# A change to a kernel

A Trainium2 kernel in raw Bass. Each change is traced through the code before it is run; then its result is given, and at the end why.

## The inputs

From the reference program:

~~~python
kernel_name = 'mk_decoder_preln_d1_seqx_r4_3c2e36'
~~~

The reference program's inputs, by name, type and shape:

~~~text
x: float32 [8, 256, 512]
ctx_2048: float32 [8, 256, 512]
mask_BxSx4224_bf0: bool [8, 256, 1056]
L0_attn_w_qkv: float32 [512, 1536]
L0_attn_w_out: float32 [512, 512]
L0_xattn_wq: float32 [512, 512]
L0_xattn_wk: float32 [512, 512]
L0_xattn_wv: float32 [512, 512]
L0_xattn_wo: float32 [512, 512]
L0_ffn_wg: float32 [512, 8]
L0_ffn_W: float32 [8, 512, 512]
L0_ffn_b: float32 [8, 512]
~~~

## The kernel

This version passes the check below. Parts that the changes do not touch are left out, as marked.

~~~python
from contextlib import ExitStack
import concourse.bass as bass
from concourse import mybir
F32 = mybir.dt.float32
F32R = mybir.dt.float32r
BF16 = mybir.dt.bfloat16
I32 = mybir.dt.int32
U32 = mybir.dt.uint32
ALU = mybir.AluOpType
ACT = mybir.ActivationFunctionType
AX = mybir.AxisListType
P = 128
B, S, D = 8, 256, 512
DC = D // P
TB = S // P
NT = B * TB
H, HD = 16, 32
HG = P // HD
G = H // HG
E = 8
STAGED = 3
# ... lines 22 to 24 left out
def free_ap(ap, offset, dims):
    return bass.AP(tensor=ap.tensor, offset=ap.offset + offset, ap=[list(ap.ap[0])] + dims)
# ... lines 27 to 32 left out
def three_pass(pe_matmul, out, lhs, rhs, first=True, last=True):
    (lh, ll), (rh, rl) = lhs, rhs
    steps = [(a, b) for a, b in zip(lh, rh)] + [(a, b) for a, b in zip(lh, rl)] + [(a, b) for a, b in zip(ll, rh)]
# ... lines 36 to 38 left out
def self_attention(nc, ident, x, w_qkv, w_out, x1, xin, xr, x1_out, x1_last_out, x1_first_in, stage, stage_in, next_weights):
    scale = float(HD) ** -0.5
    GH = G // 2
    HEAD_IN = 16 * 3
    NPROB, NPT = 4, 4
    STRIP = 352
    V_AT = {0: 0, 3: 128, 1: 192, 2: 288}
    with ExitStack() as cx:
        sb = lambda n, s, d=F32: cx.enter_context(nc.sbuf_tensor(n, s, d))
        ps = lambda n, s: cx.enter_context(nc.psum_tensor(n, s, F32))
        sem = lambda n: cx.enter_context(nc.semaphore(n))
# ... lines 50 to 74 left out
        consts, tick, tick_sp = sem("a_consts"), sem("a_tick"), sem("a_tick_sp")
        w_split_hi, w_split, wo_split = sem("w_split_hi"), sem("w_split"), sem("wo_split")
        ln_dve, ln_rstd, xn_ready = sem("a_ln_dve"), sem("a_ln_rstd"), sem("a_xn_ready")
        job_done, job_hi, job_ev = sem("a_job_done"), sem("a_job_hi"), sem("a_job_ev")
        stacked = [[sem(f"stacked_{half}_{j}") for j in range(HG)] for half in range(2)]
        s_done, mx_done, ex_done = sem("s_done"), sem("mx_done"), sem("ex_done")
# ... lines 81 to 84 left out
        SLOTS = {0: ["q3"], 2: ["k3"], 4: ["w0"], 5: ["w1", "X0"], 6: ["X1"], 7: ["y0"], 8: ["y1"], 9: ["q0"], 10: ["k0"],
                 11: ["q1", "k1"], 12: ["u0"], 13: ["u1"], 14: ["q2"], 15: ["k2"]}
        OWN, LATE = ("q3", "k3", "w0", "w1"), ("y0", "y1")
        ORDER = [j for s in sorted(SLOTS) for j in SLOTS[s]]
        PROLOGUE = ["X0", "X1", "q0", "k0", "q1", "k1", "q2", "k2", "u0", "u1"]
# ... lines 90 to 92 left out
        T_LAG, LO_LAG, RINV_LAG, AV_LAG, R_LAG, ON_LAG, OT_LAG = 2, 3, 3, 4, 5, 6, 7
        LO_JOB_LAG = 1
# ... lines 95 to 102 left out
        def number(j, n):
# ... lines 104 to 110 left out
        def hi_at(j, n):
            if isinstance(n, int) and n < 0:
                return PROLOGUE.index(j)
            order = [i for i in ORDER if has(i, n) and i not in LATE]
            return len(PROLOGUE) + n * HI_JOBS + order.index(j)
        def bank(j, n):
            return job_ps[(job_at(j, n) if isinstance(n, int) else len(PROLOGUE) - len(LATE) + number(j, n)) % 2]
# ... lines 118 to 152 left out
        def parts_of(j, n):
# ... lines 154 to 157 left out
            if j[0] in "uw":
                first = 0 if j[0] == "u" else GH * STRIP
# ... lines 160 to 166 left out
            at = lambda part: qk[:, i // GH, w + part, i % GH, :]
# ... lines 168 to 206 left out
        def _(pool):
# ... lines 208 to 211 left out
            nc.gpsimd.affine_select(out=ident[:], in_=ident[:], compare_op=ALU.not_equal, fill=1.0, base=0,
                                    pattern=[[-1, P]], channel_multiplier=1).then_inc(consts, 1)
            nc.gpsimd.affine_select(out=mask[:, P:], in_=mask[:, P:], compare_op=ALU.is_ge, fill=NEG, base=0,
                                    pattern=[[-1, P]], channel_multiplier=1).then_inc(consts, 1)
# ... lines 216 to 246 left out
        CONSTS = 9
        @block.scalar
        def _(act):
# ... lines 250 to 270 left out
            def slot(n, h):
                e = head_at(h, 0, n)
                if e is not None:
                    g, j = divmod(e, HG)
                    act.wait_ge(mx_done, n * H + h + 1)
                    for q, cols in ((0, slice(0, P)), (1, slice(P, 3 * P))):
                        a = nc.scalar.activation(prob[:, e % NPROB, cols], prob[:, e % NPROB, cols], ACT.Exp, scale=-1.0,
                                                 bias=nmax[:, e, q:q + 1], accum_out=rsum[:, g, q, j:j + 1])
# ... lines 279 to 307 left out
        def _(pe):
# ... lines 309 to 322 left out
            def slot(n, h):
# ... lines 324 to 343 left out
                if a is not None:
# ... lines 345 to 353 left out
                    at = g * STRIP + V_AT[j] - HD * j
# ... lines 355 to 379 left out
        def _(dve):
# ... lines 381 to 416 left out
            def slot(n, h):
                before = h - LO_JOB_LAG
# ... lines 419 to 450 left out
                if g is not None:
                    dve.wait_ge(ot_hi_done, groups_before(h, OT_LAG, n) + 1)
                    nc.vector.tensor_tensor(ot_lo[:, g, :], o_sb, ot_hi[:, g, :].bitcast(F32),
                                            ALU.subtract).then_inc(ot_done, 1)
                g = group_at(h, RINV_LAG, n)
                if g is not None:
                    before = groups_before(h, RINV_LAG, n)
                    dve.wait_ge(ex_done, before * HG + HG)
                    nc.vector.reciprocal(rinv8[:, g, :, :], rsum[:, g, :, :]).then_inc(rinv8_done, 1)
                    dve.wait_ge(rinv8_done, before + 1)
                    wait(dve, ot_done, before)
# ... lines 462 to 468 left out
            for h in range(H):
                slot(0, h)
            with dve.Fori(1, B - 1) as n:
                for h in range(H):
                    slot(n, h)
            for h in range(H):
# ... lines 475 to 481 stand in the diff
    KC = KEYS // P
    with ExitStack() as cx:
        sb = lambda n, s, d=F32: cx.enter_context(nc.sbuf_tensor("b_" + n, s, d))
        sem = lambda n: cx.enter_context(nc.semaphore("b_" + n))
        raw = stage + [sb("raw_o", [P, DC, D])]
        wt_hi = {n: sb(f"w{n}t_hi", [P, DC, D], F32R) for n in "qkvo"}
        wt_lo = {n: sb(f"w{n}t_lo", [P, DC, D], F32R) for n in "qkvo"}
        wg_sb = sb("wg", [P, DC, E])
# ... lines 490 to 492 left out
        xt_hi, xt_lo = sb("xt_hi", [P, DC, S], F32R), sb("xt_lo", [P, DC, S], F32R)
        qt_hi, qt_lo = sb("qt_hi", [P, DC, S], F32R), sb("qt_lo", [P, DC, S], F32R)
        kt_hi, kt_lo = sb("kt_hi", [P, DC, KEYS], F32R), sb("kt_lo", [P, DC, KEYS], F32R)
        v_hi, v_lo = sb("v_hi", [P, KC, D], F32R), sb("v_lo", [P, KC, D], F32R)
        smax, nmax, rsum, rinv = sb("smax", [P, TB]), sb("nmax", [P, TB]), sb("rsum", [P, TB]), sb("rinv", [P, TB])
        prob = sb("prob", [P, TB, KEYS])
# ... lines 499 to 509 stand in the diff
        c_hi, c_split = sem("c_hi"), sem("c_split")
        max_done, mx_done, ex_done, rinv_done = sem("max_done"), sem("mx_done"), sem("ex_done"), sem("rinv_done")
        ORDER = ("X0 X1 s0 s1 C0 C1 q0 q1 p0 p1 q2 q3 o0 o1 o2 o3 k0 y0 y1 k1 k2 k3 v0 Y0 Y1 v1 l0 l1").split()
        FRONT = "XCqkv"
        LAST = [j for j in ORDER if j[0] not in FRONT]
        PROLOGUE = ("wq0 wq1 wq2 wq3 wk0 wk1 X0 X1 wk2 wk3 q0 q1 C0 C1 q2 q3 wv0 wv1 k0 k1 wv2 wv3 k2 k3 wo0 v0 wo1 v1 "
# ... lines 516 to 518 left out
        def order(n):
            return ORDER if not isinstance(n, int) or n < B - 1 else LAST
        def count(j, n, kind):
            if isinstance(n, int) and n < 0:
                return kind(PROLOGUE).index(j)
            return len(kind(PROLOGUE)) + n * len(kind(ORDER)) + kind(order(n)).index(j)
# ... lines 525 to 530 stand in the diff
            return ring[(len(PROLOGUE) + order(n).index(j)) % RING]
        assert len(ORDER) % RING == 0
        def parts_of(j, n):
            b, i = bank(j, n), int(j[-1])
            toks = slice(i * P, (i + 1) * P)
            chunked = b[:, :].rearrange("p (c n) -> p c n", c=DC)
            return {"w": lambda: (wt_hi[j[1]][:, i, :], wt_lo[j[1]][:, i, :], b[:, :]),
# ... lines 538 to 540 left out
                    "k": lambda: (kt_hi[:, i, S:], kt_lo[:, i, S:], b[:, 0:S]),
                    "v": lambda: (v_hi[:, TB + i, :], v_lo[:, TB + i, :], b[:, :]),
                    "p": lambda: (pt_hi[:, 2 * i:2 * i + 2, :], pt_lo[:, 2 * i:2 * i + 2, :],
                                  b[:, :].rearrange("p (c n) -> p c n", c=2)),
                    "o": lambda: (ot_hi[:, i, :], ot_lo[:, i, :], b[:, 0:S])}[j[0]]()
        block = cx.enter_context(nc.Block())
        @block.sync
# ... lines 548 to 553 stand in the diff
            sp.wait_ge(x1_last_out, 16)
            sp.dma_start(xr[:], batch_rows(x1, 0)).then_inc(xr_in, 16)
            sp.dma_start(wg_sb[:], chunks(wg)).then_inc(wg_in, 16)
            sp.wait_ge(xn_ready, TB)
            sp.dma_start(xin[:], batch_rows(x1, 1)).then_inc(x_in, 16)
            sp.wait_ge(c_split, 1)
            sp.wait_ge(job_done, done_at("C1", -1))
            sp.dma_start(cin[:], batch_rows(ctx, 1)).then_inc(c_in, 16)
            for i, n in enumerate("qkv"):
                sp.wait_ge(job_done, done_at(f"w{n}3", -1))
                sp.dma_start(stage[i][:], w[i].rearrange("(c p) h -> p c h", p=P)).then_inc(expert_in[i], 16)
            def batch(n, more, load):
                if load:
                    sp.wait_ge(xn_ready, (n + 2) * TB)
                    sp.dma_start(xin[:], batch_rows(x1, n + 2)).then_inc(x_in, 16)
                    sp.wait_ge(c_split, n + 2)
                    sp.wait_ge(job_done, done_at("C1", n))
                    sp.dma_start(cin[:], batch_rows(ctx, n + 2)).then_inc(c_in, 16)
                sp.wait_ge(job_ev, ev_at("y1", n))
                sp.dma_start(batch_rows(x2n[:, 0:D], n), x2_sb[:]).then_inc(x2_out, 16)
                if more:
                    sp.dma_start(xr[:], batch_rows(x1, n + 1)).then_inc(xr_in, 16)
                sp.wait_ge(xn3_ready, (n + 1) * TB)
                sp.dma_start(batch_rows(x2n[:, D:], n), xn3_sb[:]).then_inc(xn3_out, 16)
# ... lines 578 to 583 left out
        def _(pool):
            nc.gpsimd.memset(expo[:], -0.5).then_inc(consts, 1)
            pool.wait_ge(consts, 1)
            def rstd_ln2(k):
                pool.wait_ge(ln_dve, k * 5 + 5)
                nc.gpsimd.tensor_tensor(rstd[:, 0, :], veps[:, 0, :], expo[:], ALU.pow).then_inc(ln_rstd, 1)
# ... lines 590 to 602 stand in the diff
                act.wait_ge(job_done, done_at(j, n))
                hi, _, src = parts_of(j, n)
                nc.scalar.copy(hi, src).then_inc(job_hi, 1)
# ... lines 606 to 612 left out
            def batch(n):
                for j in order(n):
                    if j[0] == "s":
                        q = int(j[1])
                        act.wait_ge(mx_done, n * TB + q + 1)
                        nc.scalar.activation(prob[:, q, :], bank(j, n)[:, :], ACT.Exp, scale=scale,
# ... lines 619 to 624 stand in the diff
            with act.Fori(1, B - 1) as n:
                batch(n)
            batch(B - 1)
        @block.tensor
        def _(pe):
            def wait_bank(j, n):
                if isinstance(n, int) and n < 0:
                    before, of = PROLOGUE.index(j) - RING, -1
# ... lines 633 to 635 left out
                else:
                    before = order(n).index(j) - RING
# ... lines 638 to 643 left out
                if last[0] == "s":
                    pe.wait_ge(ex_done, of * TB + int(last[1]) + 1)
                else:
                    pe.wait_ge(job_ev, ev_at(last, of))
            def job(j, n):
# ... lines 649 to 688 left out
                elif j[0] == "p":
                    pe.wait_ge(ex_done, (n + 1) * TB)
# ... lines 691 to 694 left out
                elif j[0] == "o":
                    if i == 0:
                        pe.wait_ge(job_ev, ev_at("p1", n))
# ... lines 698 to 702 left out
                elif j[0] == "y":
                    if i == 0:
                        pe.wait_ge(job_ev, ev_at("o3", n))
# ... lines 706 to 708 left out
                else:
                    if i == 0:
                        pe.wait_ge(job_ev, ev_at("Y1", n))
                    for c in chunks:
                        m = nc.tensor.matmul(b[:, 0:E], xt3[:, c, toks], wg_sb[:, c, :], start=c == 0, stop=c == DC - 1)
                m.then_inc(job_done, 1)
# ... lines 715 to 723 stand in the diff
            batch(B - 1)
        @block.vector
        def _(dve):
            def norm_stats(which, k, src, done):
                for t in range(TB):
                    nc.vector.bn_stats(stats[:, which, t, :], src[:, t, :]).then_inc(done, 1)
                for t in range(TB):
                    dve.wait_ge(done, k * 5 + 1 + t)
                    dve.sem_inc(tick, 1)
                    nc.vector.bn_aggr(mv[:, which, t, :], stats[:, which, t, :]).then_inc(done, 1)
                dve.wait_ge(done, k * 5 + 4)
                nc.vector.tensor_scalar(veps[:, which, :], mv[:, which, :, 1], EPS, None, ALU.add).then_inc(done, 1)
            def norm_apply(which, dst, src, ready):
                for t in range(TB):
                    nc.vector.tensor_scalar(dst[:, t, :], src[:, t, :], mv[:, which, t, 0:1], rstd[:, which, t:t + 1],
                                            ALU.subtract, ALU.mult).then_inc(ready, 1)
            def ln2_stats(k):
                if isinstance(k, int) and k == 0:
                    dve.wait_ge(x1_first_in, 16)
                else:
                    dve.wait_ge(x_in, k * 16)
                dve.sem_inc(tick, 1)
# ... lines 746 to 769 left out
            def batch(n):
                for j in order(n):
                    if j[0] == "s":
                        q = int(j[1])
                        dve.wait_ge(job_done, done_at(j, n))
                        dve.sem_inc(tick, 1)
                        nc.vector.tensor_reduce(smax[:, q:q + 1], bank(j, n)[:, :], AX.X, ALU.max).then_inc(max_done, 1)
# ... lines 777 to 779 left out
                    elif j[0] == "y":
# ... lines 781 to 786 left out
                        nc.vector.scalar_tensor_tensor(x2_sb[:, i, :], bank(j, n)[:, :], rinv[:, i:i + 1], xr[:, i, :],
                                                       ALU.mult, ALU.add).then_inc(job_ev, 1)
                    elif j[0] == "Y":
                        dve.wait_ge(job_done, done_at(j, n))
                        nc.vector.tensor_copy(xt3[:, :, int(j[1]) * P:(int(j[1]) + 1) * P],
# ... lines 792 to 801 stand in the diff
                        nc.vector.reciprocal(rinv[:], rsum[:]).then_inc(rinv_done, 1)
                    if j == "y1":
                        dve.wait_ge(job_ev, ev_at("y1", n))
                        dve.sem_inc(tick, 1)
                        norm_stats(1, n, x2_sb, ln3_dve)
                    if j == ("k1" if order(n) is ORDER else "y1"):
                        wait(dve, xn3_out, 16 * n)
                        dve.wait_ge(ln3_rstd, n + 1)
# ... lines 810 to 821 stand in the diff
    BEHIND = 5
    RX = 6
    FIRST = 5
    YB = 3
    RING = 7
# ... lines 827 to 833 stand in the diff
        wt_hi, wt_lo = sb("wt_hi", [P, DC, E * D], F32R), sb("wt_lo", [P, DC, E * D], F32R)
# ... lines 835 to 881 stand in the diff
        def turn(i, k):
            return i + k // RX
        def column(t, i, k, c):
            return t[:, k, c:c + 1] if isinstance(i, int) else t[:, bass.ds(i * RX + k, 1), c]
        @block.sync
        def _(sp):
            for e in range(E):
# ... lines 889 to 930 stand in the diff
            def gather(i, k):
                m = number_of(i, k)
                pool.wait_ge(gather_no_done, m + 1)
                pool.sem_inc(tick_pool, 1)
                pool.indirect_dma_start(rows(k, slice(0, 2 * D)), None, x2n,
                                        bass.IndirectOffsetOnAxis(ap=gather_no[:, k % RX, :], axis=0),
                                        bounds_check=N - 1, oob_is_err=False).then_inc(rows_in[k % RX], 16)
            def scatter(i, k):
# ... lines 939 to 941 left out
                pool.sem_inc(tick_pool, 1)
                pool.indirect_dma_start(out, bass.IndirectOffsetOnAxis(ap=scatter_no[:, k % RX, :], axis=0),
                                        y_sb[:, k % YB, :], None, bounds_check=N - 1, oob_is_err=False)\
                    .then_inc(out_done[k % RX], 16)
            def step(i, k):
# ... lines 947 to 949 left out
            blocks_loop(pool, step)
            for m in range(BLOCKS - BEHIND, BLOCKS):
                scatter(0, m)
            for k in range(BLOCKS - RX, BLOCKS):
# ... lines 954 to 974 stand in the diff
                m = number_of(i, k)
                act.wait_ge(t_done, m + 1)
                nc.scalar.copy(xt_hi[:, k % 2, :], t_ps[k % 2][:, :]).then_inc(xt_hi_done, 1)
                gather_numbers(i, k + AHEAD)
                if k >= 1:
                    scatter_numbers(i, k - 1)
            blocks_loop(act, step)
            scatter_numbers(0, BLOCKS - 1)
        @block.tensor
        def _(pe):
            def w_job(i):
# ... lines 986 to 990 left out
                for o in range(DC):
                    m = nc.tensor.transpose(ring[i % RING][:, o * P:(o + 1) * P],
                                            stage[e % STAGED][:, o, c * P:(c + 1) * P], ident[:])
# ... lines 994 to 1007 stand in the diff
            pe.wait_ge(w_split, W_JOBS)
            def transposes(i, k):
                m = number_of(i, k)
                pe.wait_ge(rows_in[k % RX], (turn(i, k) + 1) * 16)
# ... lines 1012 to 1017 left out
            def product(i, k):
                m = number_of(i, k)
                e = pe.value_load(owner_i[0:1, bass.ds(m, 1)] if not isinstance(m, int) else owner_i[0:1, m:m + 1],
                                  min_val=0, max_val=E - 1)
# ... lines 1022 to 1030 left out
            def step(i, k):
                transposes(i, k)
                if k >= 1:
                    product(i, k - 1)
            blocks_loop(pe, step)
# ... lines 1036 to 1077 stand in the diff
                e, c = divmod(i, DC)
                dve.wait_ge(w_hi_done, i + 1)
                nc.vector.tensor_tensor(wt_lo[:, c, e * D:(e + 1) * D], ring[i % RING][:, :],
                                        wt_hi[:, c, e * D:(e + 1) * D].bitcast(F32), ALU.subtract).then_inc(w_split, 1)
            dve.wait_ge(bias_in, 16)
            dve.wait_ge(owner_done, 1)
            def finish(i, k):
                m = number_of(i, k)
                e = dve.value_load(owner_i[0:1, bass.ds(m, 1)] if not isinstance(m, int) else owner_i[0:1, m:m + 1],
                                   min_val=0, max_val=E - 1)
                if k >= YB:
                    dve.wait_ge(out_done[(k - YB) % RX], (turn(i, k - YB) + 1) * 16)
# ... lines 1090 to 1094 left out
                nc.vector.scalar_tensor_tensor(y_sb[:, k % YB, :], y_sb[:, k % YB, :], gate, rows(k, slice(0, D)),
                                               ALU.mult, ALU.add).then_inc(fin_done, 1)
            def step(i, k):
                m = number_of(i, k)
                dve.wait_ge(xt_hi_done, m + 1)
                nc.vector.tensor_tensor(xt_lo[:, k % 2, :], t_ps[k % 2][:, :], xt_hi[:, k % 2, :].bitcast(F32),
                                        ALU.subtract).then_inc(xt_done, 1)
                if k >= 1:
                    finish(i, k - 1)
            blocks_loop(dve, step)
            finish(0, BLOCKS - 1)
# ... lines 1106 to 1115 stand in the diff
        x1_out, x1_last_out, x2n_out = sem("x1_out"), sem("x1_last_out"), (sem("x2_out"), sem("xn3_out"))
        rows_tensor = lambda n: cx.enter_context(nc.sbuf_tensor(n, [P, TB, D], F32))
        xin, xr = rows_tensor("xin"), rows_tensor("xr")
        x1_first_in = sem("x1_first_in")
        stage_in = [cx.enter_context(nc.semaphore(f"stage_in{i}")) for i in range(STAGED)]
        expert_in = [cx.enter_context(nc.semaphore(f"expert_in{i}")) for i in range(STAGED)]
# ... lines 1122 to 1131 stand in the diff
    import numpy as np
    from concourse.bass_utils import run_bass_kernel_spmd
    rows = lambda t: np.ascontiguousarray(np.asarray(t).reshape(B * S, D))
    arrays = {"x": rows(x), "ctx": rows(ctx_2048), "w_qkv": L0_attn_w_qkv, "w_out": L0_attn_w_out, "wq": L0_xattn_wq,
              "wk": L0_xattn_wk, "wv": L0_xattn_wv, "wo": L0_xattn_wo, "wg": L0_ffn_wg, "w": L0_ffn_W,
              "bias": L0_ffn_b}
# ... lines 1138 to 1145 left out
~~~

## The check

Each version is built for the chip and then run in the instruction-level simulator with its race detector on. The run must end, and the outputs must be finite and agree with the reference within bounds. A version can fail by a data race, a semaphore race, a deadlock, NaN or inf, wrong values, a read of memory that it has not written, or a refusal by the build. The simulator fills memory that was never written with NaN and refuses most reads of bytes that still belong to an earlier tile.

## Change 1, to the kernel above

~~~diff
--- before.py
+++ after.py
@@ -475,7 +475,102 @@
                 slot(B - 1, h)
             for h in range(EPILOGUE_SLOTS):
                 slot(B, h)
-def cross_attention(nc, ident, logits, x1, x1_out, x1_last_out, x1_first_in, ctx, wv, wo, wg, x2n, x2n_out, xin, xr, x2_sb, xn3_sb, stage, stage_in, w, expert_in):
+class Routing:
+    SLOTS_OF = B * S
+    ROWS = E * SLOTS_OF + (E + 3) * P
+    STEPS = 9
+    def __init__(self, nc, cx):
+        sb = lambda n, s, d=F32: cx.enter_context(nc.sbuf_tensor("r_" + n, s, d))
+        sem = lambda n: cx.enter_context(nc.semaphore("r_" + n))
+        self.table = nc.dram_tensor("slots", [self.ROWS, 2], I32).ap()
+        self.logits = sb("logits", [P, TB, E])
+        self.lmax, self.diff, self.eq = sb("lmax", [P, TB]), sb("diff", [P, TB, E]), sb("eq", [P, TB, E])
+        self.ex, self.gsum = sb("ex", [P, TB, E]), sb("gsum", [P, TB])
+        self.rank_i, self.rank = sb("rank_i", [P, E], I32), sb("rank", [P, E])
+        self.best, self.onehot = sb("best", [P, TB]), sb("onehot", [P, TB, E], BF16)
+        self.before, self.ones = sb("before", [P, P], BF16), sb("ones", [P, P], BF16)
+        self.next_i, self.next = sb("next_i", [P, E], I32), sb("next", [P, E])
+        self.place, self.slot, self.slot_i = sb("place", [P, TB, E]), sb("slot", [P, TB]), sb("slot_i", [P, TB], U32)
+        self.entry = sb("entry", [P, TB, 2], I32)
+        self.token = sb("token", [P, TB])
+        self.ranks_ps = cx.enter_context(nc.psum_tensor("r_ranks", [P, TB + 1, E], F32))
+        self.consts, self.token_done, self.entries_in = sem("consts"), sem("token_done"), sem("entries_in")
+        self.step, self.diff_done, self.ex_done = sem("step"), sem("diff_done"), sem("ex_done")
+        self.onehot_done, self.gate_done = sem("onehot_done"), sem("gate_done")
+        self.ranks_done, self.slot_done = sem("ranks_done"), sem("slot_done")
+    CONSTS = 8
+    def constants(self, nc, pool):
+        nc.gpsimd.memset(self.before[:], 1.0).then_inc(self.consts, 1)
+        nc.gpsimd.memset(self.ones[:], 1.0).then_inc(self.consts, 1)
+        nc.gpsimd.iota(self.rank_i[:], pattern=[[-1, E]], base=E, channel_multiplier=0).then_inc(self.consts, 1)
+        nc.gpsimd.iota(self.next_i[:], pattern=[[self.SLOTS_OF, E]], base=0, channel_multiplier=0).then_inc(self.consts, 1)
+        nc.gpsimd.iota(self.entry[:, :, 0], pattern=[[P, TB]], base=0, channel_multiplier=1).then_inc(self.token_done, 1)
+        pool.wait_ge(self.consts, 4)
+        pool.wait_ge(self.token_done, 1)
+        nc.gpsimd.tensor_copy(self.rank[:], self.rank_i[:]).then_inc(self.consts, 1)
+        nc.gpsimd.tensor_copy(self.next[:], self.next_i[:]).then_inc(self.consts, 1)
+        nc.gpsimd.tensor_copy(self.token[:], self.entry[:, :, 0]).then_inc(self.consts, 1)
+        nc.gpsimd.affine_select(out=self.before[:], in_=self.before[:], compare_op=ALU.is_gt, fill=0.0, base=0,
+                                pattern=[[1, P]], channel_multiplier=-1).then_inc(self.consts, 1)
+    def choose(self, nc, dve, n):
+        done = n * self.STEPS
+        over_e = lambda t: free_ap(t, 0, [[1, TB], [0, E]])
+        nc.vector.tensor_reduce(self.lmax[:], self.logits[:], AX.X, ALU.max).then_inc(self.step, 1)
+        dve.wait_ge(self.step, done + 1)
+        nc.vector.tensor_tensor(self.diff[:], self.logits[:], over_e(self.lmax[:]), ALU.subtract).then_inc(self.diff_done, 1)
+        nc.vector.tensor_tensor(self.eq[:], self.logits[:], over_e(self.lmax[:]), ALU.is_equal).then_inc(self.step, 1)
+        dve.wait_ge(self.step, done + 2)
+        nc.vector.tensor_tensor(self.eq[:], self.eq[:], free_ap(self.rank[:], 0, [[0, TB], [1, E]]), ALU.mult)\
+            .then_inc(self.step, 1)
+        dve.wait_ge(self.step, done + 3)
+        nc.vector.tensor_reduce(self.best[:], self.eq[:], AX.X, ALU.max).then_inc(self.step, 1)
+        dve.wait_ge(self.step, done + 4)
+        nc.vector.tensor_tensor(self.onehot[:], self.eq[:], over_e(self.best[:]), ALU.is_equal).then_inc(self.onehot_done, 1)
+        dve.wait_ge(self.ex_done, n + 1)
+        nc.vector.tensor_reduce(self.gsum[:], self.ex[:], AX.X, ALU.add).then_inc(self.step, 1)
+        dve.wait_ge(self.step, done + 5)
+        dve.wait_ge(self.token_done, n + 1)
+        nc.vector.reciprocal(self.entry[:, :, 1].bitcast(F32), self.gsum[:]).then_inc(self.gate_done, 1)
+    def exponentials(self, nc, act, n):
+        act.wait_ge(self.diff_done, n + 1)
+        nc.scalar.activation(self.ex[:], self.diff[:], ACT.Exp).then_inc(self.ex_done, 1)
+    def count(self, nc, pe, n):
+        pe.wait_ge(self.onehot_done, n + 1)
+        out, oh = self.ranks_ps, self.onehot
+        nc.tensor.matmul(out[:, 0, :], self.before[:], oh[:, 0, :], start=True, stop=True)
+        for t in range(TB):
+            nc.tensor.matmul(out[:, t + 1, :], self.ones[:], oh[:, 0, :], start=True, stop=False)
+            m = nc.tensor.matmul(out[:, t + 1, :], (self.before if t + 1 < TB else self.ones)[:], oh[:, 1, :],
+                                 start=False, stop=True)
+        m.then_inc(self.ranks_done, 1)
+    assert TB == 2
+    def place_tokens(self, nc, dve, n):
+        done = n * self.STEPS
+        dve.wait_ge(self.ranks_done, n + 1)
+        nc.vector.tensor_tensor(self.place[:], self.ranks_ps[:, 0:TB, :], free_ap(self.next[:], 0, [[0, TB], [1, E]]),
+                                ALU.add).then_inc(self.step, 1)
+        dve.wait_ge(self.step, done + 6)
+        nc.vector.tensor_tensor(self.place[:], self.place[:], self.onehot[:], ALU.mult).then_inc(self.step, 1)
+        nc.vector.tensor_tensor(self.next[:], self.next[:], self.ranks_ps[:, TB, :], ALU.add).then_inc(self.step, 1)
+        dve.wait_ge(self.step, done + 8)
+        nc.vector.tensor_reduce(self.slot[:], self.place[:], AX.X, ALU.add).then_inc(self.step, 1)
+        dve.wait_ge(self.step, done + 9)
+        nc.vector.tensor_copy(self.slot_i[:], self.slot[:]).then_inc(self.slot_done, 1)
+    def store_entries(self, nc, pool, tick, n, more):
+        pool.wait_ge(self.gate_done, n + 1)
+        pool.wait_ge(self.slot_done, n + 1)
+        pool.sem_inc(tick, 1)
+        for t in range(TB):
+            pool.indirect_dma_start(self.table, bass.IndirectOffsetOnAxis(ap=self.slot_i[:, t:t + 1], axis=0),
+                                    self.entry[:, t, :], None).then_inc(self.entries_in, 16)
+        if more:
+            pool.wait_ge(self.entries_in, (n + 1) * 16 * TB)
+            pool.sem_inc(tick, 1)
+            nc.gpsimd.tensor_scalar(self.token[:], self.token[:], float(S), None, ALU.add).then_inc(self.consts, 1)
+            pool.wait_ge(self.consts, n + self.CONSTS + 1)
+            pool.sem_inc(tick, 1)
+            nc.gpsimd.tensor_copy(self.entry[:, :, 0], self.token[:]).then_inc(self.token_done, 1)
+def cross_attention(nc, ident, routing, x1, x1_out, x1_last_out, x1_first_in, ctx, wv, wo, wg, x2n, x2n_out, xin, xr, x2_sb, xn3_sb, stage, stage_in, w, expert_in):
     scale = float(D) ** -0.5
     RING = 7
     KEYS = 2 * S
@@ -499,11 +594,14 @@
         pt_hi, pt_lo = sb("pt_hi", [P, KC, S], F32R), sb("pt_lo", [P, KC, S], F32R)
         ot_hi, ot_lo = sb("ot_hi", [P, DC, S], F32R), sb("ot_lo", [P, DC, S], F32R)
         xt3 = sb("xt3", [P, DC, S])
+        unused = sb("unused", [P, Routing.ROWS // P, 2], I32)
+        assert Routing.ROWS % P == 0
         ring = [cx.enter_context(nc.psum_tensor(f"b_bank{i}", [P, D], F32)) for i in range(RING)]
         w_in = stage_in + [sem("wo_in")]
         wg_in, x_in, xr_in, c_in = (sem(n) for n in ("wg_in", "x_in", "xr_in", "c_in"))
         x2_out, xn3_out = x2n_out
-        consts, tick = sem("consts"), sem("tick")
+        consts, unused_done, init_in = sem("consts"), sem("unused_done"), sem("init_in")
+        tick, tick_pool = sem("tick"), sem("tick_pool")
         ln_dve, ln_rstd, xn_ready = sem("ln_dve"), sem("ln_rstd"), sem("xn_ready")
         ln3_dve, ln3_rstd, xn3_ready = sem("ln3_dve"), sem("ln3_rstd"), sem("xn3_ready")
         job_done, job_hi, job_ev = sem("job_done"), sem("job_hi"), sem("job_ev")
@@ -525,6 +623,10 @@
         done_at = lambda j, n: count(j, n, list) + 1
         ev_at = lambda j, n: count(j, n, ev_jobs) + 1
         hi_at = lambda j, n: count(j, n, hi_jobs) + 1
+        def has_routing(n):
+            return not isinstance(n, int) or n > 0
+        def route_after(n):
+            return "C1" if order(n) is ORDER else "s1"
         def bank(j, n):
             if isinstance(n, int) and n < 0:
                 return ring[PROLOGUE.index(j) % RING]
@@ -548,6 +650,8 @@
         def _(sp):
             chunks = lambda t: t.rearrange("(c p) n -> p c n", p=P)
             sp.dma_start(cin[:], batch_rows(ctx, 0)).then_inc(c_in, 16)
+            sp.wait_ge(unused_done, 2)
+            sp.dma_start(routing.table.rearrange("(p k) c -> p k c", p=P), unused[:]).then_inc(init_in, 16)
             sp.dma_start(raw[2][:], chunks(wv)).then_inc(w_in[2], 16)
             sp.dma_start(raw[3][:], chunks(wo)).then_inc(w_in[3], 16)
             sp.wait_ge(x1_out, 16 * (B - 1))
@@ -590,13 +694,23 @@
             def rstd_ln3(k):
                 pool.wait_ge(ln3_dve, k * 5 + 5)
                 nc.gpsimd.tensor_tensor(rstd[:, 1, :], veps[:, 1, :], expo[:], ALU.pow).then_inc(ln3_rstd, 1)
+            nc.gpsimd.memset(unused[:], 0).then_inc(unused_done, 1)
+            pool.wait_ge(unused_done, 1)
+            nc.gpsimd.iota(unused[:, :, 0], pattern=[[1, Routing.ROWS // P]], base=B * S, channel_multiplier=Routing.ROWS // P)\
+                .then_inc(unused_done, 1)
             rstd_ln2(0)
+            routing.constants(nc, pool)
             rstd_ln2(1)
-            with pool.Fori(0, B - 2) as n:
+            rstd_ln3(0)
+            rstd_ln2(2)
+            pool.wait_ge(init_in, 16)
+            with pool.Fori(1, B - 2) as n:
+                routing.store_entries(nc, pool, tick_pool, n - 1, True)
                 rstd_ln3(n)
                 rstd_ln2(n + 2)
-            rstd_ln3(B - 2)
-            rstd_ln3(B - 1)
+            for n in (B - 2, B - 1):
+                routing.store_entries(nc, pool, tick_pool, n - 1, True)
+                rstd_ln3(n)
         @block.scalar
         def _(act):
             def hi_part(j, n):
@@ -619,6 +733,8 @@
                                              bias=nmax[:, q:q + 1], accum_out=rsum[:, q:q + 1]).then_inc(ex_done, 1)
                     if j in hi_jobs(order(n)):
                         hi_part(j, n)
+                    if j == route_after(n) and has_routing(n):
+                        routing.exponentials(nc, act, n - 1)
                     if j == "o3" and order(n) is ORDER:
                         ctx_hi(n + 1)
             batch(0)
@@ -715,9 +831,12 @@
             for j in PROLOGUE:
                 job(j, -1)
             pe.wait_ge(wg_in, 16)
+            pe.wait_ge(routing.consts, Routing.CONSTS)
             def batch(n):
                 for j in order(n):
                     job(j, n)
+                    if j == "p1" and has_routing(n):
+                        routing.count(nc, pe, n - 1)
             batch(0)
             with pe.Fori(1, B - 1) as n:
                 batch(n)
@@ -792,10 +911,15 @@
                                               bank(j, n)[:, :].rearrange("p (c n) -> p c n", c=DC)).then_inc(job_ev, 1)
                     elif j[0] == "l":
                         dve.wait_ge(job_done, done_at(j, n))
-                        nc.vector.tensor_copy(logits[:, bass.ds(n * TB + int(j[1]), 1), :],
-                                              bank(j, n)[:, 0:E].unsqueeze(1)).then_inc(job_ev, 1)
+                        nc.vector.tensor_copy(routing.logits[:, int(j[1]), :], bank(j, n)[:, 0:E]).then_inc(job_ev, 1)
                     else:
                         lo_part(j, n)
+                    if j == route_after(n) and has_routing(n):
+                        dve.wait_ge(job_ev, ev_at("l1", n - 1))
+                        dve.sem_inc(tick, 1)
+                        routing.choose(nc, dve, n - 1)
+                    if j == "o0" and has_routing(n):
+                        routing.place_tokens(nc, dve, n - 1)
                     if j == "o3" and order(n) is ORDER:
                         ctx_lo(n + 1)
                     if j == "p1":
@@ -810,12 +934,13 @@
                         norm_apply(1, xn3_sb, x2_sb, xn3_ready)
                     if j in ("k3", "v1") and (not isinstance(n, int) or n < B - 2):
                         (ln2_stats if j == "k3" else ln2_apply)(n + 2)
+            dve.wait_ge(routing.consts, Routing.CONSTS)
             batch(0)
             with dve.Fori(1, B - 2) as n:
                 batch(n)
             batch(B - 2)
             batch(B - 1)
-def mixture_of_experts(nc, ident, logits, x2n, x2n_out, w, bias, table, out, stage, expert_in):
+def mixture_of_experts(nc, ident, routing, x2n, x2n_out, w, bias, out, stage, expert_in):
     N = B * S
     BLOCKS = NT + E - 1
     AHEAD = 4
@@ -827,7 +952,7 @@
     W_JOBS = E * DC
     assert (BLOCKS - FIRST) % RX == 0 and RX % YB == 0 and FIRST > YB and RX > BEHIND
     assert STAGED * DC * D == RX * 2 * D and RX % STAGED == 0
-    TABLE_PARTS = [(0, 4), (4, 12), (12, BLOCKS)]
+    assert E * Routing.SLOTS_OF + (BLOCKS + AHEAD - N // P) * P <= Routing.ROWS
     with ExitStack() as cx:
         sb = lambda n, s, d=F32: cx.enter_context(nc.sbuf_tensor("c_" + n, s, d))
         sem = lambda n: cx.enter_context(nc.semaphore("c_" + n))
@@ -835,47 +960,40 @@
         bias_sb = sb("bias", [P, E * D])
         xt_hi, xt_lo = sb("xt_hi", [P, 2, D], F32R), sb("xt_lo", [P, 2, D], F32R)
         y_sb = sb("y_sb", [P, YB, D])
-        lmax, diff, eq = sb("lmax", [P, NT]), sb("diff", [P, NT, E]), sb("eq", [P, NT, E])
-        ex, gsum = sb("ex", [P, NT, E]), sb("gsum", [P, NT])
-        rank_i, rank = sb("rank_i", [P, E], I32), sb("rank", [P, E])
-        best, onehot = sb("best", [P, NT]), sb("onehot", [P, NT, E], BF16)
-        before, ones = sb("before", [P, P], BF16), sb("ones", [P, P], BF16)
+        upto = sb("upto", [P, E, E])
         full_i, full = sb("full_i", [P, NT], I32), sb("full", [P, NT])
-        upto = sb("upto", [P, E, E])
-        block_i, block_no = sb("block_i", [P, BLOCKS], I32), sb("block_no", [P, BLOCKS])
+        block_i, block_no = sb("block_i", [P, BLOCKS + AHEAD], I32), sb("block_no", [P, BLOCKS + AHEAD])
+        first_i, first = sb("first_i", [P, E], I32), sb("first", [P, E])
         number = sb("number", [P, E])
         over, blocks = sb("over", [P, E, NT]), sb("blocks", [P, E])
-        cum, end, start = sb("cum", [P, E, E]), sb("end", [P, E]), sb("start", [P, E])
-        past, owner, owner_i = sb("past", [P, BLOCKS, E]), sb("owner", [P, BLOCKS]), sb("owner_i", [P, BLOCKS], I32)
-        place, slot, slot_i = sb("place", [P, NT, E]), sb("slot", [P, NT]), sb("slot_i", [P, NT], U32)
-        entry = sb("entry", [P, NT, 2], I32)
-        unused = sb("unused", [P, BLOCKS, 2], I32)
+        cum, end, skip = sb("cum", [P, E, E]), sb("end", [P, E]), sb("skip", [P, E])
+        past, owner = sb("past", [P, BLOCKS + AHEAD, E]), sb("owner", [P, BLOCKS + AHEAD])
+        owner_i = sb("owner_i", [P, BLOCKS + AHEAD], I32)
+        at, at_sum, at_i = sb("at", [P, BLOCKS + AHEAD, E]), sb("at_sum", [P, BLOCKS + AHEAD]), sb("at_i", [P, BLOCKS + AHEAD], I32)
         tab = sb("tab", [P, BLOCKS + AHEAD, 2], I32)
         gather_no, scatter_no = sb("gather_no", [P, RX, 1], U32), sb("scatter_no", [P, RX, 1], U32)
-        route_ps = cx.enter_context(nc.psum_tensor("c_route", [P, 2, NT * E], F32))
         ring = [cx.enter_context(nc.psum_tensor(f"c_bank{i}", [P, D], F32)) for i in range(RING)]
         t_ps, y_ps = ring[0:2], ring[2:4]
-        bias_in, init_in, entries_in = sem("bias_in"), sem("init_in"), sem("entries_in")
+        bias_in = sem("bias_in")
         w_in = expert_in
         rows_in, out_done = [sem(f"rows_in{i}") for i in range(RX)], [sem(f"out_done{i}") for i in range(RX)]
-        tab_in = [sem(f"tab_in{i}") for i in range(len(TABLE_PARTS))]
-        consts, route, diff_done, ex_done = sem("consts"), sem("route"), sem("diff_done"), sem("ex_done")
-        onehot_done, ranks_done, entry_done, slot_done = sem("onehot_done"), sem("ranks_done"), sem("entry_done"), sem("slot_done")
-        owner_done, tick_pool = sem("owner_done"), sem("tick_pool")
+        tab_in = [sem(f"tab_in{i}") for i in range(RX)]
+        consts, route, at_done = sem("consts"), sem("route"), sem("at_done")
+        owner_done, tick_pool, tick_act = sem("owner_done"), sem("tick_pool"), sem("tick_act")
         w_done, w_hi_done, w_split = sem("w_done"), sem("w_hi_done"), sem("w_split")
         gather_no_done, scatter_no_done = sem("gather_no_done"), sem("scatter_no_done")
         t_done, xt_hi_done, xt_done = sem("t_done"), sem("xt_hi_done"), sem("xt_done")
         y_done, bias_done, fin_done = sem("y_done"), sem("bias_done"), sem("fin_done")
         block = cx.enter_context(nc.Block())
-        CONSTS_INIT, CONSTS = 8, 13
+        CONSTS = 9
         def rows(k, columns):
             place, part = divmod(k % RX, RX // STAGED)
             return stage[place][:].rearrange("p c n -> p (c n)")[:, part * 2 * D + columns.start:part * 2 * D + columns.stop]
-        def blocks_loop(engine, step):
-            for k in range(FIRST):
+        def blocks_loop(engine, step, first=FIRST, blocks=BLOCKS):
+            for k in range(first):
                 step(0, k)
-            with engine.Fori(0, (BLOCKS - FIRST) // RX) as i:
-                for k in range(FIRST, FIRST + RX):
+            with engine.Fori(0, (blocks - first) // RX) as i:
+                for k in range(first, first + RX):
                     step(i, k)
         def number_of(i, k):
             return i * RX + k
@@ -889,42 +1007,32 @@
                 if e >= STAGED:
                     sp.wait_ge(w_done, (e - STAGED + 1) * DC)
                     sp.dma_start(stage[e % STAGED][:], w[e].rearrange("(c p) h -> p c h", p=P)).then_inc(w_in[e % STAGED], 16)
-                if e == 0:
-                    sp.wait_ge(consts, CONSTS_INIT)
-                    sp.dma_start(table.rearrange("(j p) c -> p j c", p=P), unused[:]).then_inc(init_in, 16)
-                if e == 1:
-                    sp.dma_start(bias_sb[:], bass.AP(tensor=bias.tensor, offset=bias.offset, ap=[[0, P], [1, E * D]]))\
-                        .then_inc(bias_in, 16)
-            sp.wait_ge(entries_in, 16 * NT)
-            rows_of = table.rearrange("(j p) c -> p j c", p=P)
-            for (a, b), s in zip(TABLE_PARTS, tab_in):
-                sp.dma_start(tab[:, a:b, :], rows_of[:, a:b, :]).then_inc(s, 16)
+            sp.wait_ge(routing.entries_in, 16 * NT)
+            sp.wait_ge(at_done, 1)
+            def entries(i, k):
+                m = number_of(i, k)
+                row = sp.value_load(at_i[0:1, m:m + 1] if isinstance(m, int) else at_i[0:1, bass.ds(m, 1)],
+                                    min_val=0, max_val=Routing.ROWS - P)
+                place = tab[:, m, :] if isinstance(m, int) else tab[:, bass.ds(m, 1), :].rearrange("p o c -> p (o c)")
+                sp.dma_start(place, routing.table[bass.ds(row, P), :]).then_inc(tab_in[k % RX], 16)
+            assert (BLOCKS + AHEAD - 3) % RX == 0
+            blocks_loop(sp, entries, 3, BLOCKS + AHEAD)
+            sp.dma_start(bias_sb[:], bass.AP(tensor=bias.tensor, offset=bias.offset, ap=[[0, P], [1, E * D]]))\
+                .then_inc(bias_in, 16)
         @block.gpsimd
         def _(pool):
-            nc.gpsimd.memset(unused[:], 0).then_inc(consts, 1)
-            pool.wait_ge(consts, 1)
-            nc.gpsimd.iota(unused[:, :, 0], pattern=[[P, BLOCKS]], base=N, channel_multiplier=1).then_inc(consts, 1)
-            nc.gpsimd.iota(rank_i[:], pattern=[[-1, E]], base=E, channel_multiplier=0).then_inc(consts, 1)
-            nc.gpsimd.memset(before[:], 1.0).then_inc(consts, 1)
-            nc.gpsimd.memset(ones[:], 1.0).then_inc(consts, 1)
             nc.gpsimd.memset(upto[:], 1.0).then_inc(consts, 1)
-            nc.gpsimd.memset(tab[:, BLOCKS:, :], 0).then_inc(consts, 1)
-            pool.wait_ge(consts, 7)
-            nc.gpsimd.tensor_copy(rank[:], rank_i[:]).then_inc(consts, 1)
-            nc.gpsimd.affine_select(out=before[:], in_=before[:], compare_op=ALU.is_gt, fill=0.0, base=0,
-                                    pattern=[[1, P]], channel_multiplier=-1).then_inc(consts, 1)
+            nc.gpsimd.iota(full_i[:], pattern=[[P, NT]], base=0, channel_multiplier=0).then_inc(consts, 1)
+            nc.gpsimd.iota(block_i[:], pattern=[[1, BLOCKS + AHEAD]], base=0, channel_multiplier=0).then_inc(consts, 1)
+            nc.gpsimd.iota(first_i[:], pattern=[[Routing.SLOTS_OF, E]], base=0, channel_multiplier=0).then_inc(consts, 1)
+            pool.wait_ge(consts, 4)
             nc.gpsimd.affine_select(out=upto[:], in_=upto[:], compare_op=ALU.is_ge, fill=0.0, base=0,
                                     pattern=[[1, E], [-1, E]], channel_multiplier=0).then_inc(consts, 1)
-            nc.gpsimd.iota(full_i[:], pattern=[[P, NT]], base=0, channel_multiplier=0).then_inc(consts, 1)
-            nc.gpsimd.iota(block_i[:], pattern=[[1, BLOCKS]], base=0, channel_multiplier=0).then_inc(consts, 1)
-            nc.gpsimd.iota(entry[:, :, 0], pattern=[[P, NT]], base=0, channel_multiplier=1).then_inc(consts, 1)
-            pool.wait_ge(entry_done, 1)
-            pool.wait_ge(consts, CONSTS)
-            pool.wait_ge(slot_done, 1)
-            pool.wait_ge(init_in, 16)
-            for t in range(NT):
-                pool.indirect_dma_start(table, bass.IndirectOffsetOnAxis(ap=slot_i[:, t:t + 1], axis=0),
-                                        entry[:, t, :], None).then_inc(entries_in, 16)
+            nc.gpsimd.tensor_copy(full[:], full_i[:]).then_inc(consts, 1)
+            nc.gpsimd.tensor_copy(block_no[:], block_i[:]).then_inc(consts, 1)
+            nc.gpsimd.tensor_copy(first[:], first_i[:]).then_inc(consts, 1)
+            nc.gpsimd.memset(at[:], 0.0).then_inc(consts, 1)
+            routing.store_entries(nc, pool, tick_pool, B - 1, False)
             for s in x2n_out:
                 pool.wait_ge(s, 16 * B)
             pool.wait_ge(w_done, W_JOBS)
@@ -954,21 +1062,18 @@
                 pool.wait_ge(out_done[k % RX], 16 * (turn(0, k) + 1))
         @block.scalar
         def _(act):
-            act.wait_ge(diff_done, 1)
-            nc.scalar.activation(ex[:], diff[:], ACT.Exp).then_inc(ex_done, 1)
+            routing.exponentials(nc, act, B - 1)
             for e in range(E):
                 for c in range(DC):
                     i = e * DC + c
                     act.wait_ge(w_done, i + 1)
                     nc.scalar.copy(wt_hi[:, c, e * D:(e + 1) * D], ring[i % RING][:, :]).then_inc(w_hi_done, 1)
             def gather_numbers(i, k):
-                m = number_of(i, k)
+                act.wait_ge(tab_in[k % RX], (turn(i, k) + 1) * 16)
+                act.sem_inc(tick_act, 1)
                 nc.scalar.copy(gather_no[:, k % RX, :], column(tab, i, k, 0)).then_inc(gather_no_done, 1)
             def scatter_numbers(i, k):
                 nc.scalar.copy(scatter_no[:, k % RX, :], column(tab, i, k, 0)).then_inc(scatter_no_done, 1)
-            for s in tab_in:
-                act.wait_ge(s, 16)
-            act.wait_ge(consts, CONSTS)
             for m in range(AHEAD):
                 gather_numbers(0, m)
             def step(i, k):
@@ -994,14 +1099,7 @@
                 m.then_inc(w_done, 1)
             for i in range(DC):
                 w_job(i)
-            pe.wait_ge(consts, CONSTS)
-            pe.wait_ge(onehot_done, 1)
-            flat = onehot[:].rearrange("p t e -> p (t e)")
-            nc.tensor.matmul(route_ps[:, 0, :], before[:], flat, start=True, stop=False)
-            for t in range(NT - 1):
-                nc.tensor.matmul(route_ps[:, 0, (t + 1) * E:], ones[:],
-                                 free_ap(onehot[:], t * E, [[0, NT - 1 - t], [1, E]]), start=False, stop=t == NT - 2)
-            nc.tensor.matmul(route_ps[:, 1, :], ones[:], flat, start=True, stop=True).then_inc(ranks_done, 1)
+            routing.count(nc, pe, B - 1)
             for i in range(DC, W_JOBS):
                 w_job(i)
             pe.wait_ge(owner_done, 1)
@@ -1036,42 +1134,29 @@
             product(0, BLOCKS - 1)
         @block.vector
         def _(dve):
-            over_e = lambda t: free_ap(t, 0, [[1, NT], [0, E]])
-            over_t = lambda t: free_ap(t, 0, [[0, NT], [1, E]])
             steps = [0]
             def then(instruction):
                 steps[0] += 1
                 instruction.then_inc(route, 1)
                 dve.wait_ge(route, steps[0])
-            then(nc.vector.tensor_reduce(lmax[:], logits[:], AX.X, ALU.max))
-            nc.vector.tensor_tensor(diff[:], logits[:], over_e(lmax[:]), ALU.subtract).then_inc(diff_done, 1)
-            then(nc.vector.tensor_tensor(eq[:], logits[:], over_e(lmax[:]), ALU.is_equal))
+            routing.choose(nc, dve, B - 1)
+            routing.place_tokens(nc, dve, B - 1)
             dve.wait_ge(consts, CONSTS)
-            then(nc.vector.tensor_tensor(eq[:], eq[:], over_t(rank[:]), ALU.mult))
-            then(nc.vector.tensor_reduce(best[:], eq[:], AX.X, ALU.max))
-            nc.vector.tensor_tensor(onehot[:], eq[:], over_e(best[:]), ALU.is_equal).then_inc(onehot_done, 1)
-            dve.wait_ge(ex_done, 1)
-            then(nc.vector.tensor_reduce(gsum[:], ex[:], AX.X, ALU.add))
-            nc.vector.reciprocal(entry[:, :, 1].bitcast(F32), gsum[:]).then_inc(entry_done, 1)
-            nc.vector.tensor_copy(full[:], full_i[:]).then_inc(route, 1)
-            then(nc.vector.tensor_copy(block_no[:], block_i[:]))
-            steps[0] += 1
-            dve.wait_ge(ranks_done, 1)
-            then(nc.vector.tensor_reduce(number[:], free_ap(route_ps[:, 1, :], 0, [[1, E], [E, NT]]), AX.X, ALU.add))
+            then(nc.vector.tensor_tensor(number[:], routing.next[:], first[:], ALU.subtract))
             then(nc.vector.tensor_tensor(over[:], free_ap(number[:], 0, [[1, E], [0, NT]]),
                                          free_ap(full[:], 0, [[0, E], [1, NT]]), ALU.is_gt))
             then(nc.vector.tensor_reduce(blocks[:], over[:], AX.X, ALU.add))
+            nc.vector.tensor_scalar(skip[:], blocks[:], -float(P), float(Routing.SLOTS_OF), ALU.mult, ALU.add)\
+                .then_inc(route, 1)
+            steps[0] += 1
             then(nc.vector.tensor_tensor(cum[:], upto[:], free_ap(blocks[:], 0, [[0, E], [1, E]]), ALU.mult))
             then(nc.vector.tensor_reduce(end[:], cum[:], AX.X, ALU.add))
-            then(nc.vector.tensor_tensor(start[:], end[:], blocks[:], ALU.subtract))
-            then(nc.vector.tensor_scalar(start[:], start[:], float(P), None, ALU.mult))
-            then(nc.vector.tensor_tensor(place[:], route_ps[:, 0, :].rearrange("p (t e) -> p t e", e=E),
-                                         over_t(start[:]), ALU.add))
-            then(nc.vector.tensor_tensor(place[:], place[:], onehot[:], ALU.mult))
-            then(nc.vector.tensor_reduce(slot[:], place[:], AX.X, ALU.add))
-            nc.vector.tensor_copy(slot_i[:], slot[:]).then_inc(slot_done, 1)
-            then(nc.vector.tensor_tensor(past[:], free_ap(end[:], 0, [[0, BLOCKS], [1, E]]),
-                                         free_ap(block_no[:], 0, [[1, BLOCKS], [0, E]]), ALU.is_le))
+            then(nc.vector.tensor_tensor(past[:], free_ap(end[:], 0, [[0, BLOCKS + AHEAD], [1, E]]),
+                                         free_ap(block_no[:], 0, [[1, BLOCKS + AHEAD], [0, E]]), ALU.is_le))
+            then(nc.vector.tensor_tensor(at[:, :, 0:E - 1], past[:, :, 0:E - 1],
+                                         free_ap(skip[:], 0, [[0, BLOCKS + AHEAD], [1, E - 1]]), ALU.mult))
+            then(nc.vector.tensor_reduce(at_sum[:], at[:], AX.X, ALU.add))
+            nc.vector.scalar_tensor_tensor(at_i[:], block_no[:], float(P), at_sum[:], ALU.mult, ALU.add).then_inc(at_done, 1)
             then(nc.vector.tensor_reduce(owner[:], past[:], AX.X, ALU.add))
             nc.vector.tensor_scalar(owner_i[:], owner[:], float(E - 1), None, ALU.min).then_inc(owner_done, 1)
             for i in range(W_JOBS):
@@ -1106,10 +1191,8 @@
 def program(nc, x, ctx, w_qkv, w_out, wq, wk, wv, wo, wg, w, bias, out):
     with ExitStack() as cx:
         ident = cx.enter_context(nc.sbuf_tensor("ident", [P, P], F32))
-        logits = cx.enter_context(nc.sbuf_tensor("logits", [P, NT, E], F32))
         x1 = nc.dram_tensor("x1", [B * S, D], F32).ap()
         x2n = nc.dram_tensor("x2n", [B * S, 2 * D], F32).ap()
-        table = nc.dram_tensor("slots", [P * (NT + E - 1), 2], I32).ap()
         stage_tensor = lambda i: cx.enter_context(nc.sbuf_tensor(f"stage{i}", [P, DC, D], F32))
         stage = [stage_tensor(0), stage_tensor(1)]
         sem = lambda n: cx.enter_context(nc.semaphore(n))
@@ -1122,10 +1205,11 @@
         self_attention(nc, ident, x, w_qkv, w_out, x1, xin, xr, x1_out, x1_last_out, x1_first_in,
                        stage, stage_in, (wq, wk))
         stage += [stage_tensor(2)]
+        routing = Routing(nc, cx)
         x2_sb, xn3_sb = rows_tensor("x2_sb"), rows_tensor("xn3_sb")
-        cross_attention(nc, ident, logits, x1, x1_out, x1_last_out, x1_first_in, ctx, wv, wo, wg, x2n, x2n_out, xin, xr, x2_sb,
+        cross_attention(nc, ident, routing, x1, x1_out, x1_last_out, x1_first_in, ctx, wv, wo, wg, x2n, x2n_out, xin, xr, x2_sb,
                         xn3_sb, stage, stage_in, w, expert_in)
-        mixture_of_experts(nc, ident, logits, x2n, x2n_out, w, bias, table, out, stage, expert_in)
+        mixture_of_experts(nc, ident, routing, x2n, x2n_out, w, bias, out, stage, expert_in)
 def kernel(x, ctx_2048, mask_BxSx4224_bf0, L0_attn_w_qkv, L0_attn_w_out, L0_xattn_wq, L0_xattn_wk, L0_xattn_wv,
            L0_xattn_wo, L0_ffn_wg, L0_ffn_W, L0_ffn_b):
     import concourse.bacc as bacc
~~~

### Trace

**Step 1, the diff in order.**
- New `Routing`: DRAM `slots` of `ROWS` rows, SBUF `r_*`, PSUM `r_ranks`, its own semaphores; `constants`, `choose`, `exponentials`, `count`, `place_tokens`, `store_entries`.
- Cross attention: `unused`, `unused_done`, `init_in`, `tick_pool`; SP stores `unused`; the Pool loop is peeled; hooks are added at `C1`/`s1`, `p1`, `o0`; the logits now hold one batch.
- Experts: old routing, `c_route`, `TABLE_PARTS` and the table init are removed. New `skip`, `at`, `at_i`, six `tab_in`, `tick_act`, and `blocks_loop` with bounds.
- SP loads one table block per `entries` call, and the bias load moves last.
- `program`: `logits` and `table` go, `routing` comes.

**Step 2, sizes.** `ROWS` = 16384 + 11*128 = 17792, which is 139*128, so `unused` takes 1112 bytes per partition. The `r_*` tensors come to about 1.1 KiB and the old `logits` gives back 512 bytes. Growth is small and the full total cannot be formed. PSUM: `r_ranks` is 96 bytes in a bank beside seven ring banks. Before, `c_route` (1024 bytes) stood beside seven ring banks as well, so eight banks suffice.

**Step 3, are the `step` counts right?** `choose` increments five times (lmax, eq, eq, best, gsum). `place_tokens` increments four times (place, place, next, slot). The sum is `STEPS = 9`. The waits done+1..5, then 6, 8, 9 match. For n = 0 the last wait is 9; for n = 7 it is 72.

**Step 4, constants.** Two memsets and two iotas give 4, three copies give 7, and `affine_select` gives 8 = `CONSTS`. The first token update makes 9, equal to `n + self.CONSTS + 1` at n = 0. In the experts: four, then affine, three copies and a memset give 9 = `CONSTS`.

**Step 5, reuse of the routing buffers.** Could the gate of batch n overwrite `entry` while DMAs read it? `dve.wait_ge(self.token_done, n + 1)` needs the Pool copy that follows `entries_in >= n*32`. That also protects `slot_i`, since `place_tokens(n)` comes later on DVE. `ex(n)` is written after `diff_done`, whose instruction follows the wait for gsum of n-1. PE rewrites `ranks_ps` after `onehot_done`, and DVE had waited for step 8 and 9 of the previous batch. Each chain is closed by a printed wait.

**Step 6, accumulation in one bank.** `out[:, 0, :]` finishes. Then each t does start=True with `ones`, followed by start=False. Per the Trainium skill's PSUM page, start clears bits over the bank and not data. The groups run one after another, so the finished columns stay. Results are rank in tile 0, tile 0 total + rank in tile 1, and both totals.

**Step 7, can the hooks deadlock?** In batch 1 DVE passes `C1` (lo part needs ACT's hi part), then `choose(0)` waits for `ex_done`; ACT runs `exponentials(0)` after its own `C1`. PE counts after `p1`, DVE places after `o0`, Pool stores entries and then runs `rstd_ln3(1)`, whose statistics come after `y1`. In batch 7 `LAST` starts with s0, s1 and still holds p1 and o0. No cycle. Pool peels ln3(0), ln2(2), loops n = 1..5, then does 6 and 7: ln2 runs 0..7 and ln3 runs 0..7. `init_in` comes from SP after `unused_done` 2, which Pool posts first.

**Step 8, table rows.** Row r holds N + r, out of bounds for token rows. Block m of owner e gets m*128 + sum of (2048 - 128*blocks) over earlier experts, i.e. e*2048 + (m - start)*128. The extreme is m = 26 with all tokens in expert 7: 14336 + 3328 = 17664 = `ROWS - P`. The load stays inside the table. `at[:, :, E-1]` is zeroed under `CONSTS`. `number = next - first` reads `next` after the step waits.

**Step 9, expert phase order.** PE does four weight jobs, then `count(7)`, while DVE routes first. ACT's exponentials need only `diff_done`. The stores reach `entries_in` = 256 = 16*NT. The removed `act.wait_ge(consts, CONSTS)` covered the memset of the tail of `tab`, now loaded by DMA. `bias_in` still arrives, since SP has no later wait. No deadlock.

**Step 10, the `tab_in` semaphores.** SP runs `blocks_loop(sp, entries, 3, BLOCKS + AHEAD)`: m = 0, 1, 2, then i = 0..3 with k = 3..8, reaching 26. Each DMA has `.then_inc(tab_in[k % RX], 16)`. Semaphore 0 receives m = 0, 6, 12, 18, 24.

ACT waits `tab_in[k % RX] >= (turn(i, k) + 1) * 16`: for m = 0 that is 16, for m = 6 it is 32. The counts and indices agree. What keeps DMA 6 from being in flight with DMA 0? `entries` holds a `value_load` and a `dma_start`, with no wait on `tab_in` or on anything ACT posts. The last waits are `entries_in` and `at_done`, both before the loop. SP can therefore issue m = 6 while m = 0 is still landing.

The Trainium skill's DMA page says that completion on one issuing engine is not FIFO, that a DMA's 16 increments come from engines finishing independently, and that two DMAs in flight on one semaphore can satisfy a wait for the first early. `tab_in[0] >= 16` can be filled partly by m = 6, with `tab[:, 0, :]` still incomplete. All 27 loads are open this way.

**Step 11, does another line order them?** The loads write different columns of `tab`, so no buffer reuse forces a wait. `tick_act` is on ACT and does not hold SP. Elsewhere the kernel avoids the pattern: `x_in` is loaded again only after `xn_ready`, `c_in` after `c_split`, and `x1_last_out` is kept apart from `x1_out`, which is waited on at 16*(B-1). `entries_in` is shared by two DMAs, yet always waited at the full total. `tab_in` alone has intermediate waits with later increments open.

**Step 12, weighing.** Arithmetic, space growth and the hooks give no fault. The one found is the unordered increments of `tab_in`. The likely first report is a semaphore race in the expert phase; the unordered read of `tab` behind it is the second form of the same fault. A pass would require the simulator to count same-queue DMAs as finishing in order.

Verdict before the run: it fails with a semaphore race (chance of passing: 24 in 100).

### Result

The version failed with a semaphore race.

~~~text
SemaphoreRace: Activation (I-5640) waits for semaphore $200 c_tab_in0 >= 16, which can be met by SP (I-5194) (incremented it to 16) and also by SP (I-5333) (incremented it to 32): on hardware the wait may pass after either.
~~~

## Trying a fix

Step 10 found it: `$200`, `c_tab_in0`, is awaited at 16 by Activation, and SP's `entries` for m = 0 (I-5194) and m = 6 (I-5333) both raise it with no wait between. All six `tab_in` share this; SP must see a semaphore's previous load complete.

~~~diff
--- before.py
+++ after.py
@@ -1012,4 +1012,6 @@
             def entries(i, k):
                 m = number_of(i, k)
+                if k >= 3:
+                    sp.wait_ge(tab_in[(k - 3) % RX], (turn(i, k - 3) + 1) * 16)
                 row = sp.value_load(at_i[0:1, m:m + 1] if isinstance(m, int) else at_i[0:1, bass.ds(m, 1)],
                                     min_val=0, max_val=Routing.ROWS - P)
~~~

Before load m SP waits for load m - 3, and before that it waited for m - 6, the previous user of the semaphore. Targets run from 16 to 64 for m = 3 to 26, each already issued. SP waits only on its own loads, so no cycle forms, and no memory is added. The risk is a second fault behind this one, in the register-indexed `tab` loads or the new routing values. Chance of passing: 77 in 100.

The patched version passed the check.

The pass confirms that ordering SP's loads closes the race, and it shows no second fault behind it; the patched version was not run on a chip. The patch cures the fault but adds more order than needed: waiting for load m - 3 leaves at most three loads in flight, where six semaphores would allow six. That overlap is given up, and nothing of the change is undone. The try's sentence that SP must see a semaphore's previous load complete is stricter than the rule. An increment is also safe when it is ordered after the wait that did not count it.

## Why change 1 failed

What decides the case is the Trainium skill's DMA page: completions are not FIFO per issuing engine, and two DMAs in flight on one semaphore can fill a count early. Before the change each part of `TABLE_PARTS` had a semaphore of its own, with one load and one wait for 16. By that page a chip could be harmed too (not run): ACT could copy stale table numbers into `gather_no`.

The trace in hindsight. Step 10 decided it, by listing the loads that share a semaphore and finding no wait between them. Its "All 27 loads are open this way" holds for the issue of the loads but not for every wait: the last wait on each semaphore (m = 21..26) asks for that semaphore's full total and cannot be met early. Step 11's claim that `tab_in` "alone has intermediate waits with later increments open" leans partly on left-out lines, such as Pool's `step`, which likely places the gathers that increment `rows_in`. The result answers step 12's last sentence: the simulator does not take this queue's DMAs as finishing in order. The pass of the patched version, which keeps the routing hooks, agrees with steps 3 to 9 finding no fault there in the simulator.

To carry over. When one bulk load becomes a loop of DMAs over a ring of semaphores, check that each later increment of a semaphore is ordered after the wait that must not count it, or after the increments which that wait counts. A wait on the issuing engine for the previous full count is one way; a chain through the engine that waits on the semaphore is another. Separate destination columns do not order the increments.
